# A change to a kernel

A Trainium2 kernel in raw Bass for eight cores. Each change is traced through the code before it is run; then its result is given, and at the end why.

## The inputs

From the reference program:

~~~python
kernel_name = 'mk_seq_postln_d1_jaxref_1024_0c76b8'
def setup_inputs(seed: int = 0):
    np.random.seed(seed)
    _w = jnp.asarray
    def _L0_attn_setup():
        import jax, jax.numpy as jnp
        import numpy as np
        B, S, D = (4, 2048, 1024)
        DK, DV = (1024, 1024)
        key = jax.random.key(seed)
        ks = jax.random.split(key, 5)
        x = jax.random.normal(ks[0], (B, S, D), dtype=jnp.float32)
        scale = 1.0 / np.sqrt(D)
        Wq = jax.random.normal(ks[1], (D, DK), dtype=jnp.float32) * scale
        Wk = jax.random.normal(ks[2], (D, DK), dtype=jnp.float32) * scale
        Wv = jax.random.normal(ks[3], (D, DV), dtype=jnp.float32) * scale
        Wo = jax.random.normal(ks[4], (DV, DV), dtype=jnp.float32) * (1.0 / np.sqrt(DV))
        return {'x': x, 'Wq': Wq, 'Wk': Wk, 'Wv': Wv, 'Wo': Wo}
    _L0_attn_in = _L0_attn_setup()
    def _L0_ffn_setup():
        import jax, jax.numpy as jnp
        import numpy as np
        EMBED_DIM = 1024
        HIDDEN_DIM = 4096
        NUM_EXPERTS = 8
        TOP_K = 2
        key = jax.random.key(seed)
        ks = jax.random.split(key, 4)
        std1 = float(np.sqrt(2.0 / EMBED_DIM))
        std2 = float(np.sqrt(2.0 / HIDDEN_DIM))
        x = jax.random.normal(ks[0], (1, 2048, EMBED_DIM), dtype=jnp.float32)
        w_router = jax.random.normal(ks[1], (EMBED_DIM, NUM_EXPERTS), dtype=jnp.float32) * 0.02
        w1 = jax.random.normal(ks[2], (NUM_EXPERTS, EMBED_DIM, HIDDEN_DIM), dtype=jnp.float32) * std1
        b1 = jnp.zeros((NUM_EXPERTS, HIDDEN_DIM), dtype=jnp.float32)
        w2 = jax.random.normal(ks[3], (NUM_EXPERTS, HIDDEN_DIM, EMBED_DIM), dtype=jnp.float32) * std2
        b2 = jnp.zeros((NUM_EXPERTS, EMBED_DIM), dtype=jnp.float32)
        return {'x': x, 'w_router': w_router, 'w1': w1, 'b1': b1, 'w2': w2, 'b2': b2}
    _L0_ffn_in = _L0_ffn_setup()
    _d = {
        "L0_attn_x": _L0_attn_in["x"],
        "L0_attn_Wq": _L0_attn_in["Wq"],
        "L0_attn_Wk": _L0_attn_in["Wk"],
        "L0_attn_Wv": _L0_attn_in["Wv"],
        "L0_attn_Wo": _L0_attn_in["Wo"],
        "L0_ffn_w_router": _L0_ffn_in["w_router"],
        "L0_ffn_w1": _L0_ffn_in["w1"],
        "L0_ffn_b1": _L0_ffn_in["b1"],
        "L0_ffn_w2": _L0_ffn_in["w2"],
        "L0_ffn_b2": _L0_ffn_in["b2"],
    }
    _x0 = _d["L0_attn_x"]
    _d["L0_attn_x"] = jax.random.normal(jax.random.fold_in(jax.random.key(seed), 1), (8, 4096, 1024), dtype=_x0.dtype)
    del _x0
    return _d
~~~

## The kernel

This version passes the check below. Parts that the changes do not touch are left out, as marked.

~~~python
import numpy as np
import ml_dtypes
import concourse.bass as bass
import concourse.mybir as mybir
from concourse.bass_utils import run_bass_kernel_spmd
F32 = mybir.dt.float32
BF16 = mybir.dt.bfloat16
U32 = mybir.dt.uint32
AF = mybir.ActivationFunctionType
ALU = mybir.AluOpType
AX = mybir.AxisListType
S = 4096
DM = 1024
DH = 4096
NE = 8
DC = DM // 128
HC = DH // 128
NT = S // 128
NG = NT // 2
NEG = -1.0e30
EPS = 1e-5
STAGES = [(12, 4), (8, 2), (7, 1)]
NS = sum(n for n, _ in STAGES)
NBIG = STAGES[0][0]
CONV_FLIGHT = 4
def blocks_of(qt):
    return qt // 4 + 1
def blocks_before(qt):
    return sum(blocks_of(t) for t in range(qt))
def strips_of(g):
    return g // 2 + 1
def strips_before(g):
    return sum(strips_of(i) for i in range(g))
def build_nc():
    nc = bass.Bass("TRN2", target_bir_lowering=False)
    T, V, A, G, SP = nc.tensor, nc.vector, nc.scalar, nc.gpsimd, nc.sync
    def dram_in(name, shape):
        return nc.dram_tensor(name, shape, F32, kind="ExternalInput").ap()
    def dram(name, shape, dt):
        return nc.dram_tensor(name, shape, dt, kind="Internal").ap()
    x_h = dram_in("x", [S, DM])
    wq_h = dram_in("wq", [DM, DM])
    wk_h = dram_in("wk", [DM, DM])
    wv_h = dram_in("wv", [DM, DM])
# ... lines 45 to 48 left out
    w2_h = dram_in("w2", [NE, DH, DM])
    b2_h = dram_in("b2", [NE, DM])
    y_h = nc.dram_tensor("y", [S, DM], F32, kind="ExternalOutput").ap()
    w1t = [dram(f"w1t{i}", [NE * 128, DC * 1024], BF16) for i in range(4)]
    w2t = [dram(f"w2t{i}", [NE * 128, 4 * DM], BF16) for i in range(8)]
    g_h = dram("gq", [NG, 128, DC, 256], BF16)
    x1_h = dram("x1_dram", [S, DM], BF16)
    list_h = dram("places", [NE * S, 2], U32)
    og_h = dram("og", [2 * S, DM], BF16)
    f32 = np.float32
    ar = np.arange
# ... lines 60 to 65 left out
    sacc_c = nc.inline_tensor(np.tile(32.0 * ar(8), (128, 1)).astype(ml_dtypes.bfloat16), "saccc")
# ... lines 67 to 71 left out
    rows = lambda v: np.tile(np.asarray(v, f32).reshape(1, -1), (128, 1))
    parts = [
# ... lines 74 to 82 left out
        ("p4", (128.0 * ar(4)[None, :] + ar(128)[:, None]).astype(f32)),
        ("p", ar(128)[:, None].astype(f32)),
        ("eps", np.full((128, 1), EPS, f32)),
        ("pw1", (ar(4)[:, None] + 512.0 * ar(8)[None, :]).reshape(1, 32) + 4.0 * ar(128)[:, None]),
    ]
    at, col = {}, 0
    for n, a in parts:
        at[n] = slice(col, col + a.shape[1])
        col += a.shape[1]
    cst_c = nc.inline_tensor(np.concatenate([a.astype(f32) for _, a in parts], 1), "cstc")
    def sem(name):
        return nc.alloc_semaphore(name)
    def sbt(name, shape, dt):
        return nc.alloc_sbuf_tensor(name, shape, dt)
# ... lines 97 to 99 left out
    before = sbt("before", [128, 128], BF16)
    ones = sbt("ones", [128, 128], BF16)
    cst = sbt("cst", [128, col], F32)
# ... lines 103 to 125 left out
    def attention_memory():
        with nc.sbuf_tensor("x_tm", [128, NT, DM], BF16) as x_tm, \
                nc.sbuf_tensor("xT", [128, 8, DC, 512], BF16) as xT, \
                nc.sbuf_tensor("wvo", [128, DC, DM], BF16) as wvo:
            def prep():
                with nc.sbuf_tensor("wa", [128, DC, DM], BF16) as wa, \
                        nc.sbuf_tensor("wk_raw", [128, DC, DM], BF16) as wk_raw, \
                        nc.sbuf_tensor("wqT", [128, DC, DM], BF16) as wqT:
                    return wa, wk_raw, wqT
            def loop():
                with nc.sbuf_tensor("row", [128, 3, S], BF16) as row, \
                        nc.sbuf_tensor("pT", [128, 2, 4, 256], BF16) as pT, \
                        nc.sbuf_tensor("gq_sb", [128, 2, DC, 256], BF16) as gq, \
                        nc.sbuf_tensor("uT", [128, DC, 256], BF16) as uT, \
                        nc.sbuf_tensor("xr32", [128, 2, DM], F32) as xr32, \
                        nc.sbuf_tensor("x1t", [128, 2, DM], BF16) as x1t, \
                        nc.sbuf_tensor("x1T", [128, 2, DC, 128], BF16) as x1T:
                    return row, pT, gq, uT, xr32, x1t, x1T
            return x_tm, xT, wvo, prep(), loop()
    x_tm, xT, wvo, prep_mem, loop_mem = attention_memory()
    wa, wk_raw, wqT = prep_mem
    row, pT, gq, uT, xr32, x1t, x1T = loop_mem
    def flat(ap):
        return ap.rearrange("p a b c -> p (a b c)")
    wv_raw = flat(xT[:, 2:4]).rearrange("p (a b) -> p a b", b=DM)
# ... lines 151 to 153 left out
    b2cut = wvo[0:8, 2:5, :]
    wkT = x_tm[:, 16:24, :]
    b1raw = x_tm[0:8, 24:32, :].rearrange("p a b -> p (a b)").bitcast(F32)
    gst = wk_raw[:].rearrange("p a b -> p (a b)").rearrange("p (s c t) -> p s c t", s=2, c=DC)
    def expert_memory():
        with nc.sbuf_tensor("hT", [128, HC, 512], BF16) as hT, \
                nc.sbuf_tensor("w1_sb", [128, 4, DC, 1024], BF16) as w1, \
                nc.sbuf_tensor("w2_sb", [128, 8, 4, DM], BF16) as w2, \
                nc.sbuf_tensor("idx", [128, NS, 4], U32) as idx, \
                nc.sbuf_tensor("lst", [128, NS, 4, 2], U32) as lst, \
                nc.sbuf_tensor("widx", [128, NS], U32) as widx, \
                nc.sbuf_tensor("w1idx", [128, NBIG, 4, DC], U32) as w1idx, \
                nc.sbuf_tensor("ohj", [128, NS, NE], F32) as ohj, \
                nc.sbuf_tensor("b1x", [128, HC, NE], F32) as b1x, \
                nc.sbuf_tensor("b1j", [128, 2, HC], F32) as b1j, \
                nc.sbuf_tensor("xr_sb", [128, 4, DM], BF16) as xr, \
                nc.sbuf_tensor("xgT", [128, DC, 512], BF16) as xgT, \
                nc.sbuf_tensor("orow", [128, 4, DM], BF16) as orow, \
                nc.sbuf_tensor("wT", [24, S], BF16) as wT:
            return hT, w1, w2, idx, lst, widx, w1idx, ohj, b1x, b1j, xr, xgT, orow, wT
    (hT, w1, w2, idx, lst, widx, w1idx, ohj, b1x, b1j, xr, xgT, orow, wT) = expert_memory()
    scratch = hT[:].rearrange("p a b -> p (a b)").bitcast(F32)
    scol = 0
    def cut(*shape):
        nonlocal scol
        n = int(np.prod(shape))
        ap = scratch[:, scol:scol + n]
        scol += n
        if len(shape) == 2:
            ap = ap.rearrange("p (a b) -> p a b", b=shape[1])
        return ap
# ... lines 185 to 202 left out
    mt_e = cut(NS + 1)
# ... lines 204 to 206 left out
    mt_same = cut(NS)
    mt_w = cut(NS)
    mt_w1 = cut(NBIG, 32)
    mt_w24 = cut(NT * 12).bitcast(BF16).rearrange("p (t e) -> p t e", e=24)
    NCB = 4
    cbuf = w1[:].rearrange("p a b c -> p (a b c)")
    c_x1 = cbuf[:, 0:NCB * DM].rearrange("p (a b) -> p a b", b=DM)
# ... lines 214 to 216 left out
    bS = nc.alloc_psum_tensor("bS", [128, 2, 512], F32)
    bT = nc.alloc_psum_tensor("bT", [128, 512], F32)
    bR = nc.alloc_psum_tensor("bR", [128, 512], F32)
    bU = nc.alloc_psum_tensor("bU", [128, 4, 512], F32)
# ... lines 221 to 227 left out
    s_w = {n: sem(f"{n}_in") for n in ("wq", "wk", "wv", "wo")}
# ... lines 229 to 232 left out
    s_mm = sem("pe_prep_product")
    s_mmA = sem("act_prep_product_out")
    s_mmV = sem("dve_prep_product_out")
    s_gst = [sem(f"g_out{i}") for i in range(2)]
    s_gq = [sem(f"g_in{i}") for i in range(2)]
    s_b1 = sem("pe_b1_transposed")
    s_b1v = sem("dve_b1_out")
    s_b2v = sem("dve_b2_cut")
    s_bo = sem("biases_out")
    s_S = sem("pe_scores")
# ... lines 243 to 267 left out
    s_conv2 = [sem(f"w2_converted{i}") for i in range(CONV_FLIGHT)]
# ... lines 269 to 281 left out
    s_w2 = [sem(f"w2_in{i}") for i in range(8)]
# ... lines 283 to 298 left out
    TR = ([("wq", c) for c in range(8)] + [("wk", c) for c in range(8)] +
          [("wv", c) for c in range(8)] + [("x", t) for t in range(NT)])
    MM = ([("a", c, h) for c in range(8) for h in range(2)] +
# ... lines 302 to 305 left out
    def copied(count, even):
        return (count + 1) // 2 if even else count // 2
    def tr_source(k):
        kind, c = k
        if kind == "x":
            return lambda d: x_tm[:, c, d * 128:(d + 1) * 128]
        src = {"wq": wa, "wk": wk_raw, "wv": wv_raw}[kind]
        return lambda d: src[:, c, d * 128:(d + 1) * 128]
    def tr_target(k):
        kind, c = k
        if kind == "x":
            return xT[:, c // 4, :, (c % 4) * 128:(c % 4 + 1) * 128]
        dst = {"wq": wqT, "wk": wkT, "wv": wvT}[kind]
        return dst[:, :, c * 128:(c + 1) * 128]
    def mm_target(k):
        kind, c, h = k
        if kind == "g":
            return gst[:, c % 2, h, :]
        return {"a": wa, "vo": wvo}[kind][:, c, h * 512:(h + 1) * 512]
    tiles = [m for n, m in STAGES for _ in range(n)]
    tiles_before = [sum(tiles[:i]) for i in range(NS + 1)]
    def pe_program():
        def transposes(k):
            i = tr_at[k]
            if i >= 4:
                T.wait_ge(s_trA if i % 2 == 0 else s_trV, copied(i - 3, i % 2 == 0))
            src = tr_source(k)
            for d in range(8):
                ins = T.transpose(bU16[:, i % 4, d * 128:(d + 1) * 128], src(d), eye[:])
            ins.then_inc(s_tr, 1)
        def product(k, left, right):
            i = mm_at[k]
            if i >= 2:
                T.wait_ge(s_mmA if i % 2 == 0 else s_mmV, copied(i - 1, i % 2 == 0))
            for d in range(DC):
                ins = T.matmul(bS[:, i % 2, :], left(d), right(d), start=(d == 0),
                               stop=(d == DC - 1))
            ins.then_inc(s_mm, 1)
        def all_copied(count):
            T.wait_ge(s_trA, copied(count, True))
            T.wait_ge(s_trV, copied(count, False))
        def all_products_out(count):
            T.wait_ge(s_mmA, copied(count, True))
            T.wait_ge(s_mmV, copied(count, False))
# ... lines 350 to 430 left out
        def x1_transposes(qt):
            T.wait_ge(s_x1, qt + 1)
            if qt % 2 == 0:
                T.wait_ge(s_pos, qt // 2)
            else:
                T.wait_ge(s_R1a, qt)
            for d in range(DC):
                ins = T.transpose(bR16[:, d * 128:(d + 1) * 128],
                                  x1t[:, qt % 2, d * 128:(d + 1) * 128], eye[:])
            ins.then_inc(s_R1, 1)
        def logits(g):
            T.wait_ge(s_R1a, 2 * g + 2)
            for t in range(2):
                for d in range(DC):
                    ins = T.matmul(bR[:, t * 8:(t + 1) * 8], x1T[:, t, d, :], wr_sb[:, d, :],
                                   start=(d == 0), stop=(d == DC - 1))
            ins.then_inc(s_R2, 1)
        def ranks(g):
            T.wait_ge(s_sel, g + 1)
            for t in range(2):
                o = bR[:, 16 + t * 8:24 + t * 8]
                T.matmul(o, before[:], sel[:, t, :], start=True, stop=False)
                if t:
                    T.matmul(o, ones[:], sel[:, 0, :], start=False, stop=False)
                ins = T.matmul(o, ones[:], sacc[:], start=False, stop=True)
            ins.then_inc(s_R3, 1)
        def attention_out(g):
            T.wait_ge(s_Ua, g + 1)
            T.wait_ge(s_Uv, g + 1)
            for t in range(2):
                for h in range(2):
                    for d in range(DC):
                        ins = T.matmul(bU[:, 2 * t + h, :], uT[:, d, t * 128:(t + 1) * 128],
                                       wvo[:, d, h * 512:(h + 1) * 512], start=(d == 0),
                                       stop=(d == DC - 1))
                ins.then_inc(s_O, 1)
# ... lines 467 to 502 left out
        def rows_transposes(k, i):
            m = tiles_before[k] + i
            if i == 0:
                T.wait_ge(s_xr, 16 * tiles_before[k + 1])
            if m >= 1:
                T.wait_ge(s_Xv, m)
            for d in range(DC):
                ins = T.transpose(bX16[:, d * 128:(d + 1) * 128],
                                  xr[:, i, d * 128:(d + 1) * 128], eye[:])
            ins.then_inc(s_X, 1)
# ... lines 513 to 526 left out
        def expert_out(k, i):
# ... lines 528 to 530 left out
            for c in range(HC):
                if i == 0:
                    T.wait_ge(s_gelu, HC * k + c + 1)
                    if c % 4 == 0:
                        T.wait_ge(s_w2[c // 4], 16 * (k + 1))
                for h in range(2):
                    ins = T.matmul(bU[:, 2 * (m % 2) + h, :], hT[:, c, i * 128:(i + 1) * 128],
                                   w2[:, c // 4, c % 4, h * 512:(h + 1) * 512],
# ... lines 539 to 546 left out
        for k in range(NS):
            hidden(k)
            for i in range(tiles[k]):
                if k + 1 < NS and i < tiles[k + 1]:
                    rows_transposes(k + 1, i)
                expert_out(k, i)
        T.wait_ge(s_Fv, tiles_before[NS])
        for t in range(NT):
            T.wait_ge(s_cx[t % NCB], 32 * (t // NCB + 1))
# ... lines 556 to 566 left out
    def w1_count(k):
        return 16 * (DC * min(k + 1, NBIG) + max(0, k + 1 - NBIG))
    def dve_program():
        vv = 0
        def own(ins):
            nonlocal vv
            ins.then_inc(s_own, 1)
            vv += 1
            V.wait_ge(s_own, vv)
        V.wait_ge(s_const, 16 * 9)
        V.wait_ge(s_b1, 1)
        V.tensor_copy(out=b1T[:].rearrange("p a b -> p (a b)"), in_=bT[:, 0:HC * NE]).then_inc(s_b1v, 1)
        own(V.tensor_copy(out=b2cut[:, 0, :], in_=b2raw))
        own(V.tensor_sub(b2raw, b2raw, b2cut[:, 0, :]))
        own(V.tensor_copy(out=b2cut[:, 1, :], in_=b2raw))
        own(V.tensor_sub(b2raw, b2raw, b2cut[:, 1, :]))
        V.tensor_copy(out=b2cut[:, 2, :], in_=b2raw).then_inc(s_b2v, 1)
        def copy_transposes(k):
            i = tr_at[k]
            if i % 2 == 1:
                V.wait_ge(s_tr, i + 1)
                V.tensor_copy(out=tr_target(k),
                              in_=bU16[:, i % 4, :].rearrange("p (a b) -> p a b", b=128)
                              ).then_inc(s_trV, 1)
        def product_out(k):
            i = mm_at[k]
            if i % 2 == 1:
                V.wait_ge(s_mm, i + 1)
                if i == 17:
                    V.wait_ge(s_bo, 16 * 3)
                if k[0] != "g":
                    V.tensor_copy(out=mm_target(k), in_=bS[:, i % 2, :]).then_inc(s_mmV, 1)
                else:
                    if k[1] >= 2 and k[2] == 1:
                        V.wait_ge(s_gst[k[1] % 2], 32 * (k[1] // 2))
                    V.tensor_scalar_mul(mm_target(k), bS[:, i % 2, :], 1.0 / 32.0
                                        ).then_inc(s_mmV, 1)
        for k in TR[:16]:
# ... lines 605 to 616 left out
        def scores_out(qt):
            nb = blocks_of(qt)
            r = row[:, qt % 3, :]
            m = mx[:, qt % 2, :]
            if qt >= 2:
                V.wait_ge(s_max, qt - 1)
            for b in range(nb):
                i = blocks_before(qt) + b
                w = min(512, (qt + 1) * 128 - b * 512)
                V.wait_ge(s_S, i + 1)
                V.tensor_scalar(out=r[:, b * 512:b * 512 + w], in0=bS[:, i % 2, 0:w],
                                scalar1=0.0, scalar2=None, op0=ALU.add, op1=ALU.max,
                                accum_out=m[:, b:b + 1]).then_inc(s_Sv, 1)
            V.wait_ge(s_Sv, blocks_before(qt + 1))
            V.tensor_reduce(out=nm[:, qt % 4:qt % 4 + 1], in_=m[:, 0:nb], axis=AX.X, op=ALU.max,
                            negate=True).then_inc(s_max, 1)
        def sum_out(g):
            V.wait_ge(s_PV, strips_before(g + 1))
            V.tensor_copy(out=uT[:, 4:8, :].rearrange("p a b -> p (a b)"),
                          in_=bU[:, 2:4, :].rearrange("p a b -> p (a b)")).then_inc(s_Uv, 1)
# ... lines 637 to 652 left out
        def positions(g):
            V.wait_ge(s_R3, g + 1)
            rk = bR[:, 16:32].rearrange("p (a b) -> p a b", b=8)
            V.tensor_tensor(out=tmp[:, :, 0, :], in0=oh[:, :, 0, :], in1=rk, op=ALU.mult)
            own(V.tensor_tensor(out=tmp[:, :, 1, :], in0=oh[:, :, 1, :], in1=rk, op=ALU.mult))
            own(V.tensor_reduce(out=posf[:], in_=tmp[:], axis=AX.X, op=ALU.add))
            own(V.tensor_copy(out=pos[:, 2 * g:2 * g + 2, :], in_=posf[:]))
            own(V.tensor_add(sacc[:], sacc[:], sel[:, 0, :]))
            V.tensor_add(sacc[:], sacc[:], sel[:, 1, :]).then_inc(s_pos, 1)
        def weights(g):
            V.wait_ge(s_p8, g + 1)
            own(V.tensor_reduce(out=sm[:, 0:2], in_=p8[:], axis=AX.X, op=ALU.add))
            own(V.reciprocal(sm[:, 2:4], sm[:, 0:2]))
            w = wts[:, 2 * g:2 * g + 2, :]
            own(V.tensor_tensor(out=w, in0=p8[:, :, 0:2],
                                in1=sm[:, 2:4].unsqueeze(2).to_broadcast([128, 2, 2]), op=ALU.mult))
            own(V.tensor_tensor(out=tmp[:].rearrange("p a b c -> p (a b) c"),
                                in0=oh[:].rearrange("p a b c -> p (a b) c"),
                                in1=w.rearrange("p a b -> p (a b)").unsqueeze(2)
                                .to_broadcast([128, 4, 8]), op=ALU.mult))
            own(V.tensor_add(w8[:, 2 * g:2 * g + 2, :], tmp[:, :, 0, :], tmp[:, :, 1, :]))
        def layer_norm(g):
            for t in range(2):
# ... lines 676 to 679 left out
                V.scalar_tensor_tensor(
                    out=xr32[:, t, :], in0=bU[:, 2 * t:2 * t + 2, :].rearrange("p a b -> p (a b)"),
                    scalar=sm[:, 0:1], in1=xr32[:, t, :], op0=ALU.mult,
                    op1=ALU.add).then_inc(s_Ov, 1)
                V.wait_ge(s_Ov, qt + 1)
                V.bn_stats(bst[:, t, 0:6], xr32[:, t, 0:512])
                own(V.bn_stats(bst[:, t, 6:12], xr32[:, t, 512:1024]))
                V.bn_aggr(mv[:, t, :], bst[:, t, :]).then_inc(s_var, 1)
            for t in range(2):
# ... lines 689 to 693 left out
                V.tensor_scalar(out=x1t[:, qt % 2, :], in0=xr32[:, t, :],
                                scalar1=mv[:, t, 0:1], scalar2=rstd[:, t, 1:2],
                                op0=ALU.subtract, op1=ALU.mult).then_inc(s_x1, 1)
        V.wait_ge(s_gst[0], 16 * 8)
        V.wait_ge(s_gst[1], 16 * 8)
        scores_out(0)
        scores_out(1)
        for g in range(NG + 1):
            if g + 1 < NG:
                scores_out(2 * g + 2)
            if g < NG:
# ... lines 705 to 715 left out
            if g < NG:
                layer_norm(g)
        def bc(ap, n):
            return ap.unsqueeze(1).to_broadcast([128, n, ap.shape[-1]])
        V.tensor_scalar(out=lst[:].rearrange("p a b c -> p (a b c)"),
# ... lines 721 to 726 left out
        V.tensor_copy(out=mt_cnt, in_=bR[:, 0:8])
        own(V.tensor_tensor(out=mt_n, in0=bR[:, 0:8], in1=cst[:, at["base"]][:, 0:8],
                            op=ALU.subtract))
        own(V.tensor_tensor(out=mt_T, in0=mt_n.unsqueeze(2).to_broadcast([128, 8, 32]),
                            in1=bc(cst[:, at["thr"]], 8), op=ALU.is_ge))
        own(V.tensor_reduce(out=mt_left, in_=mt_T, axis=AX.X, op=ALU.add))
        def by_class(ap):
            return ap.rearrange("p (a b) -> p a b", b=8)
        j0 = 0
        for stage, (n, m) in enumerate(STAGES):
# ... lines 737 to 784 left out
            own(V.tensor_scalar_mul(mt_same[:, js], mt_same[:, js], 1.0e6))
            own(V.tensor_add(mt_w[:, js], mt_w[:, js], mt_same[:, js]))
            V.tensor_copy(out=widx[:, js], in_=mt_w[:, js])
            own(V.tensor_tensor(out=oe, in0=ohj[:, js, :], in1=bc(mt_cnt, n), op=ALU.mult))
            V.tensor_reduce(out=mt_end[:, js], in_=oe, axis=AX.X, op=ALU.add)
            own(V.scalar_tensor_tensor(out=mt_base[:, js], in0=cst[:, at["j"]][:, 0:n],
                                       scalar=128.0 * m, in1=mt_base[:, js], op0=ALU.mult,
# ... lines 792 to 829 left out
        def slot_bias(k):
            if k >= 1:
                V.wait_ge(s_b1j, k)
            own(V.tensor_tensor(out=b1x[:], in0=b1T[:],
                                in1=ohj[:, k, :].unsqueeze(1).to_broadcast([128, HC, 8]),
                                op=ALU.mult))
            if k >= 2:
                V.wait_ge(s_gelu, HC * (k - 1))
            V.tensor_reduce(out=b1j[:, k % 2, :], in_=b1x[:], axis=AX.X,
                            op=ALU.add).then_inc(s_b1j, 1)
        def rows_out(k, i):
            V.wait_ge(s_X, tiles_before[k] + i + 1)
            V.tensor_copy(out=xgT[:, :, i * 128:(i + 1) * 128],
                          in_=bX16.rearrange("p (a b) -> p a b", b=128)).then_inc(s_Xv, 1)
        def expert_rows(k, i):
            m = tiles_before[k] + i
            V.wait_ge(s_F, m + 1)
            if m >= 4:
                V.wait_ge(s_og[m % 4], 16 * (m // 4))
            V.tensor_copy(out=orow[:, m % 4, :],
                          in_=bU[:, 2 * (m % 2):2 * (m % 2) + 2, :].rearrange("p a b -> p (a b)")
                          ).then_inc(s_Fv, 1)
# ... lines 852 to 875 left out
    def act_program():
        def copy_transposes(k):
            i = tr_at[k]
            if i % 2 == 0:
                A.wait_ge(s_tr, i + 1)
                A.copy(out=tr_target(k),
                       in_=bU16[:, i % 4, :].rearrange("p (a b) -> p a b", b=128)
                       ).then_inc(s_trA, 1)
        def product_out(k):
            i = mm_at[k]
            if i % 2 == 0:
                A.wait_ge(s_mm, i + 1)
                if i == 16:
                    A.wait_ge(s_bo, 16 * 3)
                if k[0] != "g":
                    A.copy(out=mm_target(k), in_=bS[:, i % 2, :]).then_inc(s_mmA, 1)
                else:
                    if k[1] >= 2 and k[2] == 0:
                        A.wait_ge(s_gst[k[1] % 2], 32 * (k[1] // 2))
                    A.mul(mm_target(k), bS[:, i % 2, :], 1.0 / 32.0).then_inc(s_mmA, 1)
        for k in TR[:16]:
            copy_transposes(k)
        for k in MM[:16]:
            product_out(k)
# ... lines 900 to 905 left out
                copy_transposes(("x", t))
            for n in range(DC):
                product_out(("g", b, n))
        def row_exp(qt):
            n = (qt + 1) * 128
            A.wait_ge(s_max, qt + 1)
            A.activation(out=row[:, qt % 3, 0:n], in_=row[:, qt % 3, 0:n], func=AF.Exp,
                         bias=nm[:, qt % 4:qt % 4 + 1],
                         accum_out=lsum[:, qt % 4:qt % 4 + 1]).then_inc(s_exp, 1)
        def strip_out(g, s):
# ... lines 916 to 921 left out
            if s < strips_of(g) - 1:
                A.copy(out=dst, in_=bT16).then_inc(s_Ta, 1)
            else:
                e = (n - 1) * 256
                A.copy(out=dst[:, 0:e], in_=bT16[:, 0:e])
                A.copy(out=dst[:, e + 128:e + 256], in_=bT16[:, e + 128:e + 256]).then_inc(s_Ta, 1)
        def sum_out(g):
            A.wait_ge(s_PV, strips_before(g + 1))
            A.copy(out=uT[:, 0:4, :].rearrange("p a b -> p (a b)"),
                   in_=bU[:, 0:2, :].rearrange("p a b -> p (a b)")).then_inc(s_Ua, 1)
        def x1T_out(qt):
            A.wait_ge(s_R1, qt + 1)
            A.copy(out=x1T[:, qt % 2], in_=bR16.rearrange("p (a b) -> p a b", b=128)
                   ).then_inc(s_R1a, 1)
        def norms(g):
            for t in range(2):
                qt = 2 * g + t
                A.wait_ge(s_var, qt + 1)
                A.activation(out=rstd[:, t, 0:1], in_=mv[:, t, 1:2], func=AF.Ln,
                             bias=cst[:, at["eps"]]).then_inc(s_ln, 1)
                A.wait_ge(s_ln, qt + 1)
                A.activation(out=rstd[:, t, 1:2], in_=rstd[:, t, 0:1], func=AF.Exp,
                             scale=-0.5).then_inc(s_rstd, 1)
        row_exp(0)
        row_exp(1)
        for g in range(NG + 1):
            if g >= 1:
                x1T_out(2 * g - 2)
            n = strips_of(g) if g < NG else 0
            half = n // 2
# ... lines 952 to 970 left out
        A.copy(out=wT[:], in_=bU16[0:24].rearrange("p a b -> p (a b)")).then_inc(s_wTa, 1)
# ... lines 972 to 990 left out
    def c_norm(t):
        b = t % 2
        A.wait_ge(s_cvar, t + 1)
        A.activation(out=rstd[:, b, 0:1], in_=mv[:, b, 1:2], func=AF.Ln,
                     bias=cst[:, at["eps"]]).then_inc(s_cln, 1)
        A.wait_ge(s_cln, t + 1)
        A.activation(out=rstd[:, b, 1:2], in_=rstd[:, b, 0:1], func=AF.Exp,
                     scale=-0.5).then_inc(s_crstd, 1)
    def pool_program():
        G.dma_start(out=wr_sb[:], in_=wr_h.rearrange("(c p) e -> p c e", p=128)).then_inc(s_wr, 16)
        for n, src, dst in (("wq", wq_h, wa[:]), ("wk", wk_h, wk_raw[:]), ("wv", wv_h, wv_raw),
                            ("wo", wo_h, wo_raw)):
            G.dma_start(out=dst, in_=src.rearrange("(c p) n -> p c n", p=128)).then_inc(s_w[n], 16)
        for b in range(8):
            if b == 4:
                G.wait_ge(s_mm, 16)
                G.wait_ge(s_b1, 1)
            G.dma_start(out=x_tm[:, 4 * b:4 * b + 4, :],
                        in_=x_h[512 * b:512 * b + 512, :].rearrange("(c p) d -> p c d", p=128)
                        ).then_inc(s_x[b], 16)
        def convert_w2(i):
            e, q = i // 8, i % 8
            if i >= CONV_FLIGHT:
                G.wait_ge(s_conv2[i % CONV_FLIGHT], 16 * (i // CONV_FLIGHT))
            G.dma_start(out=w2t[q][e * 128:(e + 1) * 128, :].rearrange("p (c d) -> p c d", d=DM),
                        in_=w2_h[e, q * 512:(q + 1) * 512, :].rearrange("(c p) d -> p c d", p=128)
                        ).then_inc(s_conv2[i % CONV_FLIGHT], 16)
        def convert_w1(i):
            e, q = i // 4, i % 4
            if i >= 2:
                G.wait_ge(s_conv1[i % 2], 16 * (i // 2))
            G.dma_start(out=w1t[q][e * 128:(e + 1) * 128, :].rearrange("p (c h) -> p c h", h=1024),
                        in_=w1_h[e][:, q * 1024:(q + 1) * 1024].rearrange("(c p) h -> p c h", p=128)
                        ).then_inc(s_conv1[i % 2], 16)
        work = [14 + 5 * (g + 1) for g in range(NG)]
        G.wait_ge(s_none, 32)
        G.wait_ge(s_mm, len(MM))
        done = 0
        for g in range(NG):
            upto = min(64, int(68 * sum(work[:g + 1]) / sum(work)))
            for i in range(done, upto):
                convert_w2(i)
            done = upto
            G.wait_ge(s_pos, g + 1)
            for t in range(2):
                qt = 2 * g + t
                for k in range(2):
                    G.indirect_dma_start(
                        out=list_h, out_offset=bass.IndirectOffsetOnAxis(ap=pos[:, qt, k:k + 1], axis=0),
                        in_=tok[:, qt, k, :], in_offset=None).then_inc(s_place, 16)
        for i in range(CONV_FLIGHT):
            G.wait_ge(s_conv2[i], 16 * len(range(i, 64, CONV_FLIGHT)))
        G.wait_ge(s_place, 16 * 2 * NT)
        for i in range(2):
            G.wait_ge(s_x1o[i], 16 * NG)
        G.wait_ge(s_meta, 1)
        w1_rows = w1_h.rearrange("e d (q h) -> (e d q) h", q=4)
        last_place = G.to_reg(NE * S - 1)
        last_token = G.to_reg(S - 1)
        last_out = G.to_reg(2 * S - 1)
        last_w1 = G.to_reg(NE * DM * 4 - 1)
        last_w = G.to_reg(NE * 128 - 1)
        def list_in(k):
            for i in range(tiles[k]):
                G.indirect_dma_start(
                    out=lst[:, k, i, :], out_offset=None, in_=list_h,
                    in_offset=bass.IndirectOffsetOnAxis(ap=idx[:, k, i:i + 1], axis=0),
                    bounds_check=last_place, oob_is_err=False).then_inc(s_lst[k % 2], 16)
        def rows_in(k):
            G.wait_ge(s_lst[k % 2], 16 * sum(tiles[q] for q in range(k % 2, k + 1, 2)))
            if k >= 1:
                G.wait_ge(s_X, tiles_before[k])
            for i in range(tiles[k]):
                G.indirect_dma_start(
                    out=xr[:, i, :], out_offset=None, in_=x1_h,
                    in_offset=bass.IndirectOffsetOnAxis(ap=lst[:, k, i, 0:1], axis=0),
                    bounds_check=last_token, oob_is_err=False).then_inc(s_xr, 16)
        def w1_in(k, q):
            if k >= 1:
                G.wait_ge(s_h, HC * (k - 1) + 8 * (q + 1))
            if k < NBIG:
                for c in range(DC):
                    G.indirect_dma_start(
                        out=w1[:, q, c, :], out_offset=None, in_=w1_rows,
                        in_offset=bass.IndirectOffsetOnAxis(ap=w1idx[:, k, q, c:c + 1], axis=0),
                        bounds_check=last_w1, oob_is_err=False).then_inc(s_w1[q], 16)
            else:
                G.indirect_dma_start(
                    out=w1[:, q].rearrange("p a b -> p (a b)"), out_offset=None, in_=w1t[q],
                    in_offset=bass.IndirectOffsetOnAxis(ap=widx[:, k:k + 1], axis=0),
                    bounds_check=last_w, oob_is_err=False).then_inc(s_w1[q], 16)
        def w2_in(k):
            for q in range(8):
                if k >= 1:
                    if q < 7:
                        G.wait_ge(s_w2f, 7 * (k - 1) + q + 1)
                    else:
                        G.wait_ge(s_F, tiles_before[k])
                G.indirect_dma_start(
                    out=w2[:, q].rearrange("p a b -> p (a b)"), out_offset=None, in_=w2t[q],
                    in_offset=bass.IndirectOffsetOnAxis(ap=widx[:, k:k + 1], axis=0),
                    bounds_check=last_w, oob_is_err=False).then_inc(s_w2[q], 16)
        def rows_back(k):
            for i in range(tiles[k]):
                m = tiles_before[k] + i
                G.wait_ge(s_Fv, m + 1)
                G.indirect_dma_start(
                    out=og_h, out_offset=bass.IndirectOffsetOnAxis(ap=lst[:, k, i, 1:2], axis=0),
                    in_=orow[:, m % 4, :], in_offset=None,
                    bounds_check=last_out, oob_is_err=False).then_inc(s_og[m % 4], 16)
        list_in(0)
        w1_in(0, 0)
# ... lines 1103 to 1127 left out
    def sp_program():
        for dst, src in ((eye, eye_c), (eye8, eye8_c), (tri, tri_c), (before, before_c),
                         (ones, ones_c), (sacc, sacc_c), (cst, cst_c)):
            SP.dma_start(out=dst[:], in_=src.ap()).then_inc(s_const, 16)
        SP.dma_start(out=tok[:].rearrange("p a b c -> p (a b c)"), in_=tok_c.ap()
                     ).then_inc(s_none, 16)
        SP.dma_start(out=list_h.rearrange("(p n) k -> p (n k)", p=128), in_=none_c.ap()
                     ).then_inc(s_none, 16)
        SP.dma_start(out=b1raw, in_=b1_h).then_inc(s_const, 16)
        SP.dma_start(out=b2raw, in_=b2_h).then_inc(s_const, 16)
        SP.wait_ge(s_b2v, 1)
        for i in range(3):
            SP.dma_start(out=b2s[8 * i:8 * i + 8, :], in_=b2cut[:, i, :]).then_inc(s_bo, 16)
        for b in range(8):
            SP.wait_ge(s_mmA, copied(mm_at[("g", b, 7)] + 1, True))
            SP.wait_ge(s_mmV, copied(mm_at[("g", b, 7)] + 1, False))
            for h in range(2):
                SP.dma_start(out=g_h[2 * b + h], in_=gst[:, b % 2, :, h * 256:(h + 1) * 256]
                             ).then_inc(s_gst[b % 2], 16)
        SP.wait_ge(s_gst[0], 16 * 8)
        SP.wait_ge(s_gst[1], 16 * 8)
        def g_in(g):
            if g >= 2:
                SP.wait_ge(s_S, blocks_before(2 * g - 2))
            SP.dma_start(out=gq[:, g % 2], in_=g_h[g]).then_inc(s_gq[g % 2], 16)
        def x32_in(qt):
            if qt >= 2:
                SP.wait_ge(s_x1, qt - 1)
            SP.dma_start(out=xr32[:, qt % 2, :], in_=x_h[qt * 128:(qt + 1) * 128, :]
                         ).then_inc(s_x32[qt % 2], 16)
        def x1_out(qt):
            SP.wait_ge(s_x1, qt + 1)
            SP.dma_start(out=x1_h[qt * 128:(qt + 1) * 128, :], in_=x1t[:, qt % 2, :]
                         ).then_inc(s_x1o[qt % 2], 16)
        SP.wait_ge(s_mm, len(MM))
        g_in(0)
        g_in(1)
        x32_in(0)
        x32_in(1)
        for g in range(NG):
            if g + 2 < NG:
                g_in(g + 2)
            for t in range(2):
                qt = 2 * g + t
                x1_out(qt)
                if qt + 2 < NT:
                    x32_in(qt + 2)
        SP.wait_ge(s_h, HC * NS)
        for i in range(4):
            SP.wait_ge(s_og[i], 16 * len(range(i, tiles_before[NS], 4)))
        def c_in(t):
            b = t % NCB
            if t >= NCB:
                SP.wait_ge(s_C, t - NCB + 1)
            SP.dma_start(out=c_x1[:, b, :], in_=x1_h[t * 128:(t + 1) * 128, :]
                         ).then_inc(s_cx[b], 16)
            SP.dma_start(out=c_ab[:, b], in_=og_h[t * 256:(t + 1) * 256, :]
                         .rearrange("(p k) d -> p k d", k=2)).then_inc(s_cx[b], 16)
# ... lines 1186 to 1201 left out
def kernel(L0_attn_x, L0_attn_Wq, L0_attn_Wk, L0_attn_Wv, L0_attn_Wo,
           L0_ffn_w_router, L0_ffn_w1, L0_ffn_b1, L0_ffn_w2, L0_ffn_b2):
    B = L0_attn_x.shape[0]
# ... lines 1205 to 1224 left out
~~~

## The check

Each version is built for the chip and then run in the instruction-level simulator with its race detector on. The run must end, and the outputs must be finite and agree with the reference within bounds. A version can fail by a data race, a semaphore race, a deadlock, NaN or inf, wrong values, a read of memory that it has not written, or a refusal by the build. The simulator fills memory that was never written with NaN and refuses most reads of bytes that still belong to an earlier tile. The race detector takes semaphore waits and drains, with what follows from them, as order. Queue order serves between TensorE's matmuls and transposes, except in the row-tile case below; on another engine it does not order a compute instruction's write after an earlier compute instruction's read, whatever the distance. It also counts as data races, when nothing orders them, two engines on one PSUM bank and 32-partition quadrant, reads included; two matmuls from different row tiles of one tiling mode into one bank and quadrant; and two Pool instructions in which different Q7 cores both read or both write the same 16 partitions, the cores being counted from each operand's start partition. A wait on an engine's compute instruction covers its earlier compute instructions. Most reads of SBUF or PSUM bytes last written under another tensor's name are refused, padding included.

## Change 1, to the kernel above

~~~diff
--- before.py
+++ after.py
@@ -22,7 +22,9 @@
 STAGES = [(12, 4), (8, 2), (7, 1)]
 NS = sum(n for n, _ in STAGES)
 NBIG = STAGES[0][0]
-CONV_FLIGHT = 4
+W2KEEP = 7
+NW2D = HC - 4 * W2KEEP
+CONV_FLIGHT = 3
 def blocks_of(qt):
     return qt // 4 + 1
 def blocks_before(qt):
@@ -50,7 +52,7 @@
     b2_h = dram_in("b2", [NE, DM])
     y_h = nc.dram_tensor("y", [S, DM], F32, kind="ExternalOutput").ap()
     w1t = [dram(f"w1t{i}", [NE * 128, DC * 1024], BF16) for i in range(4)]
-    w2t = [dram(f"w2t{i}", [NE * 128, 4 * DM], BF16) for i in range(8)]
+    w2t = [dram(f"w2t{i}", [NE * 128, 4 * DM], BF16) for i in range(W2KEEP)]
     g_h = dram("gq", [NG, 128, DC, 256], BF16)
     x1_h = dram("x1_dram", [S, DM], BF16)
     list_h = dram("places", [NE * S, 2], U32)
@@ -83,6 +85,7 @@
         ("p4", (128.0 * ar(4)[None, :] + ar(128)[:, None]).astype(f32)),
         ("p", ar(128)[:, None].astype(f32)),
         ("eps", np.full((128, 1), EPS, f32)),
+        ("pw2", (128.0 * ar(4 * W2KEEP, HC)[None, :] + ar(128)[:, None]).astype(f32)),
         ("pw1", (ar(4)[:, None] + 512.0 * ar(8)[None, :]).reshape(1, 32) + 4.0 * ar(128)[:, None]),
     ]
     at, col = {}, 0
@@ -129,22 +132,22 @@
                 nc.sbuf_tensor("wvo", [128, DC, DM], BF16) as wvo:
             def prep():
                 with nc.sbuf_tensor("wa", [128, DC, DM], BF16) as wa, \
-                        nc.sbuf_tensor("wk_raw", [128, DC, DM], BF16) as wk_raw, \
-                        nc.sbuf_tensor("wqT", [128, DC, DM], BF16) as wqT:
-                    return wa, wk_raw, wqT
+                        nc.sbuf_tensor("wkq", [128, 2 * DC, DM], BF16) as wkq:
+                    return wa, wkq
             def loop():
                 with nc.sbuf_tensor("row", [128, 3, S], BF16) as row, \
                         nc.sbuf_tensor("pT", [128, 2, 4, 256], BF16) as pT, \
-                        nc.sbuf_tensor("gq_sb", [128, 2, DC, 256], BF16) as gq, \
                         nc.sbuf_tensor("uT", [128, DC, 256], BF16) as uT, \
                         nc.sbuf_tensor("xr32", [128, 2, DM], F32) as xr32, \
                         nc.sbuf_tensor("x1t", [128, 2, DM], BF16) as x1t, \
-                        nc.sbuf_tensor("x1T", [128, 2, DC, 128], BF16) as x1T:
-                    return row, pT, gq, uT, xr32, x1t, x1T
+                        nc.sbuf_tensor("x1T", [128, 2, DC, 128], BF16) as x1T, \
+                        nc.sbuf_tensor("gq_sb", [128, 2, DC, 256], BF16) as gq:
+                    return row, pT, uT, xr32, x1t, x1T, gq
             return x_tm, xT, wvo, prep(), loop()
     x_tm, xT, wvo, prep_mem, loop_mem = attention_memory()
-    wa, wk_raw, wqT = prep_mem
-    row, pT, gq, uT, xr32, x1t, x1T = loop_mem
+    wa, wkq = prep_mem
+    row, pT, uT, xr32, x1t, x1T, gq = loop_mem
+    wk_raw, wqT = wkq[:, 0:DC, :], wkq[:, DC:2 * DC, :]
     def flat(ap):
         return ap.rearrange("p a b c -> p (a b c)")
     wv_raw = flat(xT[:, 2:4]).rearrange("p (a b) -> p a b", b=DM)
@@ -154,7 +157,7 @@
     b2cut = wvo[0:8, 2:5, :]
     wkT = x_tm[:, 16:24, :]
     b1raw = x_tm[0:8, 24:32, :].rearrange("p a b -> p (a b)").bitcast(F32)
-    gst = wk_raw[:].rearrange("p a b -> p (a b)").rearrange("p (s c t) -> p s c t", s=2, c=DC)
+    gst = wkq[:].rearrange("p a b -> p (a b)").rearrange("p (s c t) -> p s c t", s=4, c=DC)
     def expert_memory():
         with nc.sbuf_tensor("hT", [128, HC, 512], BF16) as hT, \
                 nc.sbuf_tensor("w1_sb", [128, 4, DC, 1024], BF16) as w1, \
@@ -163,6 +166,7 @@
                 nc.sbuf_tensor("lst", [128, NS, 4, 2], U32) as lst, \
                 nc.sbuf_tensor("widx", [128, NS], U32) as widx, \
                 nc.sbuf_tensor("w1idx", [128, NBIG, 4, DC], U32) as w1idx, \
+                nc.sbuf_tensor("w2idx", [128, NS, NW2D], U32) as w2idx, \
                 nc.sbuf_tensor("ohj", [128, NS, NE], F32) as ohj, \
                 nc.sbuf_tensor("b1x", [128, HC, NE], F32) as b1x, \
                 nc.sbuf_tensor("b1j", [128, 2, HC], F32) as b1j, \
@@ -170,8 +174,8 @@
                 nc.sbuf_tensor("xgT", [128, DC, 512], BF16) as xgT, \
                 nc.sbuf_tensor("orow", [128, 4, DM], BF16) as orow, \
                 nc.sbuf_tensor("wT", [24, S], BF16) as wT:
-            return hT, w1, w2, idx, lst, widx, w1idx, ohj, b1x, b1j, xr, xgT, orow, wT
-    (hT, w1, w2, idx, lst, widx, w1idx, ohj, b1x, b1j, xr, xgT, orow, wT) = expert_memory()
+            return hT, w1, w2, idx, lst, widx, w1idx, w2idx, ohj, b1x, b1j, xr, xgT, orow, wT
+    (hT, w1, w2, idx, lst, widx, w1idx, w2idx, ohj, b1x, b1j, xr, xgT, orow, wT) = expert_memory()
     scratch = hT[:].rearrange("p a b -> p (a b)").bitcast(F32)
     scol = 0
     def cut(*shape):
@@ -207,6 +211,7 @@
     mt_same = cut(NS)
     mt_w = cut(NS)
     mt_w1 = cut(NBIG, 32)
+    mt_w2 = cut(NS, NW2D)
     mt_w24 = cut(NT * 12).bitcast(BF16).rearrange("p (t e) -> p t e", e=24)
     NCB = 4
     cbuf = w1[:].rearrange("p a b c -> p (a b c)")
@@ -233,7 +238,7 @@
     s_mm = sem("pe_prep_product")
     s_mmA = sem("act_prep_product_out")
     s_mmV = sem("dve_prep_product_out")
-    s_gst = [sem(f"g_out{i}") for i in range(2)]
+    s_gst = [sem(f"g_out{i}") for i in range(4)]
     s_gq = [sem(f"g_in{i}") for i in range(2)]
     s_b1 = sem("pe_b1_transposed")
     s_b1v = sem("dve_b1_out")
@@ -320,7 +325,7 @@
     def mm_target(k):
         kind, c, h = k
         if kind == "g":
-            return gst[:, c % 2, h, :]
+            return gst[:, c % 4, h, :]
         return {"a": wa, "vo": wvo}[kind][:, c, h * 512:(h + 1) * 512]
     tiles = [m for n, m in STAGES for _ in range(n)]
     tiles_before = [sum(tiles[:i]) for i in range(NS + 1)]
@@ -532,7 +537,7 @@
                 if i == 0:
                     T.wait_ge(s_gelu, HC * k + c + 1)
                     if c % 4 == 0:
-                        T.wait_ge(s_w2[c // 4], 16 * (k + 1))
+                        T.wait_ge(s_w2[c // 4], 16 * (k + 1) * (1 if c // 4 < W2KEEP else 4))
                 for h in range(2):
                     ins = T.matmul(bU[:, 2 * (m % 2) + h, :], hT[:, c, i * 128:(i + 1) * 128],
                                    w2[:, c // 4, c % 4, h * 512:(h + 1) * 512],
@@ -597,8 +602,8 @@
                 if k[0] != "g":
                     V.tensor_copy(out=mm_target(k), in_=bS[:, i % 2, :]).then_inc(s_mmV, 1)
                 else:
-                    if k[1] >= 2 and k[2] == 1:
-                        V.wait_ge(s_gst[k[1] % 2], 32 * (k[1] // 2))
+                    if k[1] >= 4 and k[2] == 1:
+                        V.wait_ge(s_gst[k[1] % 4], 32 * (k[1] // 4))
                     V.tensor_scalar_mul(mm_target(k), bS[:, i % 2, :], 1.0 / 32.0
                                         ).then_inc(s_mmV, 1)
         for k in TR[:16]:
@@ -694,10 +699,10 @@
                 V.tensor_scalar(out=x1t[:, qt % 2, :], in0=xr32[:, t, :],
                                 scalar1=mv[:, t, 0:1], scalar2=rstd[:, t, 1:2],
                                 op0=ALU.subtract, op1=ALU.mult).then_inc(s_x1, 1)
-        V.wait_ge(s_gst[0], 16 * 8)
-        V.wait_ge(s_gst[1], 16 * 8)
         scores_out(0)
         scores_out(1)
+        for i in range(4):
+            V.wait_ge(s_gst[i], 32 * 2)
         for g in range(NG + 1):
             if g + 1 < NG:
                 scores_out(2 * g + 2)
@@ -785,6 +790,14 @@
             own(V.tensor_scalar_mul(mt_same[:, js], mt_same[:, js], 1.0e6))
             own(V.tensor_add(mt_w[:, js], mt_w[:, js], mt_same[:, js]))
             V.tensor_copy(out=widx[:, js], in_=mt_w[:, js])
+            w2j = mt_w2[:, js, :]
+            own(V.scalar_tensor_tensor(
+                out=w2j, in0=mt_e[:, es].unsqueeze(2).to_broadcast([128, n, NW2D]),
+                scalar=float(DH), in1=bc(cst[:, at["pw2"]], n), op0=ALU.mult, op1=ALU.add))
+            own(V.tensor_tensor(out=w2j, in0=w2j,
+                                in1=mt_same[:, js].unsqueeze(2).to_broadcast([128, n, NW2D]),
+                                op=ALU.add))
+            V.tensor_copy(out=w2idx[:, js, :], in_=w2j)
             own(V.tensor_tensor(out=oe, in0=ohj[:, js, :], in1=bc(mt_cnt, n), op=ALU.mult))
             V.tensor_reduce(out=mt_end[:, js], in_=oe, axis=AX.X, op=ALU.add)
             own(V.scalar_tensor_tensor(out=mt_base[:, js], in0=cst[:, at["j"]][:, 0:n],
@@ -890,9 +903,13 @@
                 if k[0] != "g":
                     A.copy(out=mm_target(k), in_=bS[:, i % 2, :]).then_inc(s_mmA, 1)
                 else:
-                    if k[1] >= 2 and k[2] == 0:
-                        A.wait_ge(s_gst[k[1] % 2], 32 * (k[1] // 2))
+                    if k[1] >= 4 and k[2] == 0:
+                        A.wait_ge(s_gst[k[1] % 4], 32 * (k[1] // 4))
                     A.mul(mm_target(k), bS[:, i % 2, :], 1.0 / 32.0).then_inc(s_mmA, 1)
+        def g_in(g):
+            if g >= 2:
+                A.wait_ge(s_S, blocks_before(2 * g - 2))
+            A.dma_start(out=gq[:, g % 2], in_=g_h[g]).then_inc(s_gq[g % 2], 16)
         for k in TR[:16]:
             copy_transposes(k)
         for k in MM[:16]:
@@ -906,6 +923,10 @@
                 copy_transposes(("x", t))
             for n in range(DC):
                 product_out(("g", b, n))
+            if b == 2:
+                A.wait_ge(s_gst[0], 32)
+                g_in(0)
+                g_in(1)
         def row_exp(qt):
             n = (qt + 1) * 128
             A.wait_ge(s_max, qt + 1)
@@ -944,7 +965,11 @@
                              scale=-0.5).then_inc(s_rstd, 1)
         row_exp(0)
         row_exp(1)
+        for i in range(4):
+            A.wait_ge(s_gst[i], 32 * 2)
         for g in range(NG + 1):
+            if g + 2 < NG:
+                g_in(g + 2)
             if g >= 1:
                 x1T_out(2 * g - 2)
             n = strips_of(g) if g < NG else 0
@@ -998,7 +1023,7 @@
                      scale=-0.5).then_inc(s_crstd, 1)
     def pool_program():
         G.dma_start(out=wr_sb[:], in_=wr_h.rearrange("(c p) e -> p c e", p=128)).then_inc(s_wr, 16)
-        for n, src, dst in (("wq", wq_h, wa[:]), ("wk", wk_h, wk_raw[:]), ("wv", wv_h, wv_raw),
+        for n, src, dst in (("wq", wq_h, wa[:]), ("wk", wk_h, wk_raw), ("wv", wv_h, wv_raw),
                             ("wo", wo_h, wo_raw)):
             G.dma_start(out=dst, in_=src.rearrange("(c p) n -> p c n", p=128)).then_inc(s_w[n], 16)
         for b in range(8):
@@ -1009,7 +1034,7 @@
                         in_=x_h[512 * b:512 * b + 512, :].rearrange("(c p) d -> p c d", p=128)
                         ).then_inc(s_x[b], 16)
         def convert_w2(i):
-            e, q = i // 8, i % 8
+            e, q = i // W2KEEP, i % W2KEEP
             if i >= CONV_FLIGHT:
                 G.wait_ge(s_conv2[i % CONV_FLIGHT], 16 * (i // CONV_FLIGHT))
             G.dma_start(out=w2t[q][e * 128:(e + 1) * 128, :].rearrange("p (c d) -> p c d", d=DM),
@@ -1022,12 +1047,12 @@
             G.dma_start(out=w1t[q][e * 128:(e + 1) * 128, :].rearrange("p (c h) -> p c h", h=1024),
                         in_=w1_h[e][:, q * 1024:(q + 1) * 1024].rearrange("(c p) h -> p c h", p=128)
                         ).then_inc(s_conv1[i % 2], 16)
-        work = [14 + 5 * (g + 1) for g in range(NG)]
+        n_conv = NE * W2KEEP
+        work = [160 + 4 * (g + 1) * (g + 2) // 2 + 11 * (g + 1) for g in range(NG)]
         G.wait_ge(s_none, 32)
-        G.wait_ge(s_mm, len(MM))
         done = 0
         for g in range(NG):
-            upto = min(64, int(68 * sum(work[:g + 1]) / sum(work)))
+            upto = min(n_conv, int(n_conv * work[g] / (0.93 * work[-1])))
             for i in range(done, upto):
                 convert_w2(i)
             done = upto
@@ -1039,7 +1064,7 @@
                         out=list_h, out_offset=bass.IndirectOffsetOnAxis(ap=pos[:, qt, k:k + 1], axis=0),
                         in_=tok[:, qt, k, :], in_offset=None).then_inc(s_place, 16)
         for i in range(CONV_FLIGHT):
-            G.wait_ge(s_conv2[i], 16 * len(range(i, 64, CONV_FLIGHT)))
+            G.wait_ge(s_conv2[i], 16 * len(range(i, n_conv, CONV_FLIGHT)))
         G.wait_ge(s_place, 16 * 2 * NT)
         for i in range(2):
             G.wait_ge(s_x1o[i], 16 * NG)
@@ -1049,6 +1074,8 @@
         last_token = G.to_reg(S - 1)
         last_out = G.to_reg(2 * S - 1)
         last_w1 = G.to_reg(NE * DM * 4 - 1)
+        w2_rows = w2_h.rearrange("e h d -> (e h) d")
+        last_w2 = G.to_reg(NE * DH - 1)
         last_w = G.to_reg(NE * 128 - 1)
         def list_in(k):
             for i in range(tiles[k]):
@@ -1086,6 +1113,14 @@
                         G.wait_ge(s_w2f, 7 * (k - 1) + q + 1)
                     else:
                         G.wait_ge(s_F, tiles_before[k])
+                if q >= W2KEEP:
+                    for c in range(4):
+                        n = 4 * (q - W2KEEP) + c
+                        G.indirect_dma_start(
+                            out=w2[:, q, c, :], out_offset=None, in_=w2_rows,
+                            in_offset=bass.IndirectOffsetOnAxis(ap=w2idx[:, k, n:n + 1], axis=0),
+                            bounds_check=last_w2, oob_is_err=False).then_inc(s_w2[q], 16)
+                    continue
                 G.indirect_dma_start(
                     out=w2[:, q].rearrange("p a b -> p (a b)"), out_offset=None, in_=w2t[q],
                     in_offset=bass.IndirectOffsetOnAxis(ap=widx[:, k:k + 1], axis=0),
@@ -1142,14 +1177,10 @@
             SP.wait_ge(s_mmA, copied(mm_at[("g", b, 7)] + 1, True))
             SP.wait_ge(s_mmV, copied(mm_at[("g", b, 7)] + 1, False))
             for h in range(2):
-                SP.dma_start(out=g_h[2 * b + h], in_=gst[:, b % 2, :, h * 256:(h + 1) * 256]
-                             ).then_inc(s_gst[b % 2], 16)
-        SP.wait_ge(s_gst[0], 16 * 8)
-        SP.wait_ge(s_gst[1], 16 * 8)
-        def g_in(g):
-            if g >= 2:
-                SP.wait_ge(s_S, blocks_before(2 * g - 2))
-            SP.dma_start(out=gq[:, g % 2], in_=g_h[g]).then_inc(s_gq[g % 2], 16)
+                SP.dma_start(out=g_h[2 * b + h], in_=gst[:, b % 4, :, h * 256:(h + 1) * 256]
+                             ).then_inc(s_gst[b % 4], 16)
+        for i in range(4):
+            SP.wait_ge(s_gst[i], 32 * 2)
         def x32_in(qt):
             if qt >= 2:
                 SP.wait_ge(s_x1, qt - 1)
@@ -1160,13 +1191,9 @@
             SP.dma_start(out=x1_h[qt * 128:(qt + 1) * 128, :], in_=x1t[:, qt % 2, :]
                          ).then_inc(s_x1o[qt % 2], 16)
         SP.wait_ge(s_mm, len(MM))
-        g_in(0)
-        g_in(1)
         x32_in(0)
         x32_in(1)
         for g in range(NG):
-            if g + 2 < NG:
-                g_in(g + 2)
             for t in range(2):
                 qt = 2 * g + t
                 x1_out(qt)
~~~

### Trace

1. The hunks in order.
- Constants: `W2KEEP = 7`, `NW2D = 32 - 28 = 4`, `CONV_FLIGHT = 3`.
- `w2t` has seven tensors; constant `pw2` is [128, 4].
- Prep memory becomes `wa` plus `wkq` (2*DC rows), with `wk_raw` and `wqT` as views. In loop memory `gq` moves to the end.
- `gst` has four slots and `s_gst` four semaphores. DVE and ACT reuse waits start at b = 4.
- New `w2idx` [128, 27, 4] and scratch `mt_w2`; DVE fills them per stage.
- PE waits for four times the count on `s_w2[7]`.
- DVE's `s_gst` waits move after `scores_out(1)`.
- `g_in` moves from SP to ACT, its first two calls after b == 2.
- Pool: `convert_w2` by 7, new `work`, the `s_mm` wait removed, four indirect loads for q = 7.
- SP: four-slot output, all four semaphores awaited, no `g_in`.

2. Layout, offsets from the start of prep/loop memory. Prep: `wa` 0-16 KiB, `wkq` 16-48 KiB. Loop: `row` 0-24, `pT` 24-28, `uT` 28-32, `xr32` 32-40, `x1t` 40-44, `x1T` 44-48, `gq` 48-56. A `gst` slot is 8*512*2 = 8 KiB, so slots 0 to 3 lie at 16, 24, 32 and 40 KiB. `gq` lies past all of prep, so an early load hits no prep tensor.

3. Does `gst` now overwrite `wqT` (32-48 KiB) while it is read? Slot 2 is first written for b = 2, after `wait_ge(s_mm, i + 1)` with i at least 48. The "a" products are i = 0..15 on PE, so that wait covers the earlier PE reads. The wk and wq transposes also precede those products. All are views of the one tensor `wkq`. No overlap in time.

4. Slot reuse. b = 4 returns to slot 0. ACT's first product is n = 0, DVE's n = 1, and each waits `s_gst[0]` >= 32*(4//4) = 32. SP gives two increments of 16 for b = 0, hence 32. The b = 4 outputs come only after both engines passed that wait, so no other increment can meet it. The totals are 32*2 = 64 per semaphore, which SP, DVE and ACT each await. The counts agree.

5. Early `g_in(0)` and `g_in(1)` on ACT. They read `g_h[0]` and `g_h[1]`, both outputs of b = 0 (2*b + h). `A.wait_ge(s_gst[0], 32)` is met only when both DMAs have landed; the Trainium skill states under DMA that the full increment means the data landed. Can ACT hang here? SP needs b = 0 copied by ACT and DVE, which needs nothing from ACT after b = 2. No cycle.

6. Later `g_in`. At g = 0, `g_in(2)` waits `s_S` >= `blocks_before(2)` = 2; `row_exp(1)` already implied both scores. Slot 0 was read by qt 0 and 1 only. At g = 1, `g_in(3)` waits for `blocks_before(4)` = 4. At g = 13, `g_in(15)` waits for qt up to 27. All reads of `g_h` follow ACT's four waits for 64. Does ACT block PE? Scores 2g + 4 need what ACT issues at the top of iteration g, while the wait asks for scores up to 2g + 1, which the previous iteration's pipeline consumes. The row_exp calls inside the loop are left out; the DVE loop starts each iteration with `scores_out(2 * g + 2)`, which matches. No printed line shows a cycle.

7. Does DVE touch `gst` before its moved waits? `scores_out(0)` and `(1)` write row slots 0 and 1, at 0-16 KiB: exactly `wa`, not `gst`. `V.wait_ge(s_S, i + 1)` covers PE's product reads of `wa`. Row slot 2, at 16-24 KiB, is first written by `scores_out(2)` after the four waits. ACT's `pT` and `x1T` writes follow its own waits, and its two earlier exps stay in rows 0 and 1. `xr32` loads on SP follow its `s_gst` waits and `s_mm` of `len(MM)`. Closed.

8. Expert memory shares these bytes. It totals 196608 + 5516 = 202124 bytes, against 200 KiB = 204800 for attention, so the peak stays with attention; `cst` grows by 16 bytes. With hT at 0, `xr` lies about 165.4-173.4 KiB (row, pT, uT), `xgT` to 181.4, `orow` to 189.4, `wT` to 197.4, loop memory starting at 144. So `wT` now covers part of `x1T` and `gq`. Its ACT copy takes PE transposes of the final weights, far after the last scores and logits on PE; PE consumed `s_gq`. `xr` loads come after `s_meta` from DVE, which waited on the last attention outputs that read `uT`. `orow` over `x1t` follows `s_F`, whose chain goes through `s_xr` and Pool's `s_x1o` waits. The `s_wT` wait line is left out; ACT's read of bU16 needs it.

9. Pool without `s_mm`. `convert_w2` moves DRAM to DRAM, `w2_h` to `w2t`. Placements still wait `s_none` 32 and `s_pos`. n_conv = 56; `work[0]` = 175, `work[15]` = 880; upto runs 11 at g = 0, 55 at g = 14 (805), min(56, 60) = 56 at g = 15. i = 3 waits `s_conv2[0]` >= 16; i = 55 waits `s_conv2[1]` >= 288, given by 18 earlier. The final lengths are 19, 19, 18. e = 55//7 = 7, q = 6. Every `w2t` row is written.

10. q = 7 values. The old layout puts row 512*7 + 128*c + p in `w2[p, 7, c]`. `pw2` column c is 128*(28 + c) + p and the expert adds 4096*e; `w2_rows` has 32768 rows. A repeated expert adds 1e6, beyond `last_w2`, so the load is skipped and the old weights stay, as with `widx`. fp32 holds these integers exactly. `es` is defined in a left-out line; the same stage's expert slice is the natural reading, not proven. The fp32 to bf16 cast is issued from Pool, where the Trainium skill on DMA places casts.

11. q = 7 counts. Four increments of 16 per slot give 64*(k + 1): 64 at k = 0, 896 at k = 13, 1728 at k = 26. `s_w1` already reaches 16*(96 + 15) = 1776, so the size is no new matter. Loads for k >= 1 wait `s_F` >= `tiles_before[k]`, so slot 7's readers are finished and PE already passed the earlier wait. No increment can run ahead.

12. DVE metadata. Each `mt_w2` step is `own`, so the add and the copy see finished writes; `js` slices differ per stage. The first stage's `w2idx` columns are read by Pool after `s_meta`, a later DVE increment reached through further `own` waits. Scratch grows by 108 of 8192 columns. Shapes [128, n, 4] agree.

13. Weighing. No fault appears in the printed lines. The riskiest access is the early ACT load into `gq` during prep; the layout past 48 KiB and `A.wait_ge(s_gst[0], 32)` close it. The residual doubts are `es` and the unseen ACT loop lines. The forecast is that the version should pass.

Verdict before the run: it passes the check (chance of passing: 87 in 100).

### Result

The version passed the check. It also gave the right result on a Trainium2 chip.

## Why change 1 passed

A near version failed with a data race:

~~~text
RaceCondition: Single-core race (core 0)
WRITE(wkq) without proper synchronization with prior op READ(wkq) that updates g_out2 to 16, but this WRITE only waited on g_out2 >= 0. The prior op is SDMA packets on HWDGE queue of SP (qSPDynamicHW) engines 0,1,2,3,4,5,6,7,8,9,10,11,12,13,14,15 (#18 on engine 0).
Prior Instruction I-28643 :  SP DMACopy out=[dt.bfloat16@gq_set+1048576:[[256, 1024], [1, 1], [1, 256]]] in=[dt.bfloat16@wkq_set:[[16384, 128], [512, 8], [1, 256]]] queue=qSPDynamicHW mode=Copy oob_is_err=True cce_op=AluOpType.bypass single_packet=False ant_dge_precooked=False  update:S[g_out2]+=16
[cut]
~~~

From that version to this one:

~~~diff
--- before.py
+++ after.py
@@ -1178,5 +1178,5 @@
             SP.wait_ge(s_mmV, copied(mm_at[("g", b, 7)] + 1, False))
             for h in range(2):
-                SP.dma_start(out=g_h[2 * b + h], in_=gst[:, b % 2, :, h * 256:(h + 1) * 256]
+                SP.dma_start(out=g_h[2 * b + h], in_=gst[:, b % 4, :, h * 256:(h + 1) * 256]
                              ).then_inc(s_gst[b % 4], 16)
         for i in range(4):
~~~

`gst` becomes a ring of four slots. Here reuse is kept safe by the slot written, the slot SP sends out and the semaphore counted all using the same index. `mm_target` writes `gst[:, c % 4, h, :]`, SP reads `gst[:, b % 4, :, h * 256:(h + 1) * 256]` and increments `s_gst[b % 4]`, and both writers wait with `s_gst[k[1] % 4], 32 * (k[1] // 4)`. At b = 4, slot 0 is rewritten only after `s_gst[0]` reaches 32, that is, after both outputs of b = 0 have landed.

The near version differs only in SP's source, `gst[:, b % 2, ...]`. The message's prior read goes to offset 1048576 = 4 * 262144, which is `g_h[4]`: b = 2, h = 0. It updates `g_out2` but reads slot 0. The conflicting write is cut from the message. It is likely a b = 4 product, which waits on `s_gst[0]` and not on `g_out2`, as "only waited on g_out2 >= 0" says.

The deciding rule comes from the message: a write must be ordered after the prior read, here by a wait on the semaphore that this read updates. The skill page on DMA adds that only the full increment shows that the data has landed.

The near version also sends out slot 0 for b = 2, hence likely wrong values.

The trace in hindsight. The forecast was right. Step 4 decided it: slot 0, both b = 0 increments and the waits for 32 at b = 4. It did not quote SP's source index, the one token on which the near version fails; step 1 only noted "four-slot output".

Step 6 is false in "All reads of `g_h` follow ACT's four waits for 64". `g_in(0)` and `g_in(1)` come before those waits, behind only `A.wait_ge(s_gst[0], 32)`, as step 5 itself says; `g_in(2)` to `g_in(15)` follow the four waits.

Step 10 guessed at `es`. Steps 6, 8 and 12 leaned on left-out lines: ACT's loop, the `wT` copy's wait and the `s_meta` increment. For the inputs run, the pass settles these doubts in the simulator, and the reported chip run gave the right result.

To carry over. When a staging ring that a DMA sends out, with one semaphore per slot, changes its number of slots, check that the producer's slot, the DMA's source slot, the semaphore it increments and the semaphore awaited before reuse all use the same modulus, and recount the first reuse.
